# A change to a kernel

A Trainium2 kernel in Tile for eight cores. Each change is traced through the code before it is run; then its result is given, and at the end why.

## The inputs

From the reference program:

~~~python
kernel_name = 'mk_recurrent_d2_jaxref_r4_41cfc6'
~~~

The reference program's inputs, by name, type and shape, before any split over the cores:

~~~text
L0_attn_x: bfloat16 [4, 1024, 256]
L0_attn_qkv_w: bfloat16 [256, 768]
L0_attn_qkv_b: bfloat16 [768]
L0_attn_proj_w: bfloat16 [256, 256]
L0_attn_proj_b: bfloat16 [256]
L0_attn_rel_bias: bfloat16 [127, 16]
L0_ffn_w_router: bfloat16 [256, 32]
L0_ffn_w_gate: bfloat16 [32, 256, 256]
L0_ffn_w_up: bfloat16 [32, 256, 256]
L0_ffn_w_down: bfloat16 [32, 256, 256]
L1_attn_Wq: bfloat16 [256, 256]
L1_attn_bq: bfloat16 [256]
L1_attn_Wk: bfloat16 [256, 256]
L1_attn_bk: bfloat16 [256]
L1_attn_Wv: bfloat16 [256, 256]
L1_attn_bv: bfloat16 [256]
L1_ffn_Wg: bfloat16 [256, 8]
L1_ffn_bg: bfloat16 [8]
L1_ffn_W1: bfloat16 [8, 256, 1024]
L1_ffn_b1: bfloat16 [8, 1024]
L1_ffn_W2: bfloat16 [8, 1024, 256]
L1_ffn_b2: bfloat16 [8, 256]
~~~

## The kernel

This version passes the check below. Parts that the changes do not touch are left out, as marked.

~~~python
from contextlib import ExitStack
import numpy as np
import ml_dtypes
import concourse.bass as bass
import concourse.tile as tile
from concourse import mybir
from concourse.replica_groups import get_dma_mask_from_physical, logical_to_physical_core_id
F32 = mybir.dt.float32
BF = mybir.dt.bfloat16
U32 = mybir.dt.uint32
AF = mybir.ActivationFunctionType
OP = mybir.AluOpType
AX = mybir.AxisListType
GROUPS = [list(range(8))]
NB = 129
def input_shard_spec():
    ax = ("core_a", "core_b", "hbm")
    return {
        "L0_attn_x": (("core_a", "core_b"), "hbm", None),
        "L0_ffn_w_gate": (ax, None, None),
        "L0_ffn_w_up": (ax, None, None),
        "L0_ffn_w_down": (ax, None, None),
    }
def _consts():
    bf = ml_dtypes.bfloat16
    p = np.arange(128)
    ident = np.eye(128)
    ustrict = (p[:, None] < p[None, :]).astype(np.float64)
    uincl = (p[:, None] <= p[None, :]).astype(np.float64)
    nlow = -(p[:, None] >= p[None, :]).astype(np.float64)
    ones = np.ones((128, 128))
    seg = np.tile((np.arange(128) % 32 != 0)[None, :], (128, 1))
    iorow = np.repeat(np.arange(192)[None, :], 128, 0)
    ca = np.concatenate([ident, ones, iorow], 1).astype(bf)
    seg8 = np.tile((np.arange(64) % 8 != 0)[None, :], (128, 1))
    cb = np.concatenate([ustrict, uincl, nlow, seg, seg8], 1).astype(bf)
# ... lines 37 to 50 left out
    iota32 = np.tile(1.0 * ex, (128, 1))
    B1 = np.tile(1024.0 * e4 + 128 * core, (128, 1))
    B2 = np.tile(4096.0 + 32 * e4 - 128 - 1024 * e4, (128, 1))
    coef = np.tile(128.0 - 32 * np.arange(4), (128, 1))
    col = np.tile(np.arange(32.0), (128, 1))
    pp = p[:, None].astype(np.float64)
    mh = np.tile(np.array([-0.5] * 4 + [0.5, -1.0, 0, 0]), (128, 1))
# ... lines 58 to 60 left out
    cval = np.tile((np.arange(8) // 2)[None, :], (128, 1))
# ... lines 62 to 73 left out
    def __init__(self, tc, engine):
        self._tc, self._engine = tc, engine
    def __getattr__(self, name):
        fn = getattr(self._engine, name)
        return lambda *a, **k: self._tc.keep_in_program_order(fn(*a, **k))
def kernel(tc, ins, outs):
    nc = tc.nc
    V, S, G, PE = (_InOrder(tc, e) for e in (nc.vector, nc.scalar, nc.gpsimd, nc.tensor))
    SP = nc.sync
# ... lines 83 to 90 left out
    x2_d = nc.dram_tensor("x2_d", [4, 128, 256], BF)
    hsel_d = nc.inline_tensor(hsel_np, name="hsel")
    y_all = nc.dram_tensor("y_all", [5, 8, 128, 256], BF)
    x_all = nc.dram_tensor("x_all", [128, 8, 1024], BF)
# ... lines 95 to 99 left out
    ):
        pb = l0ps.enter_context(tc.psum_pool(name="pb", bufs=2))
        def T(name, shape, dt=F32, tag=None):
            return sb.tile(shape, dt, name=name, tag=tag or name)
        def P1(shape=(128, 512), dt=F32):
            return pg.tile(list(shape), dt, name="pg1", tag="pg1")
        def P2(shape=(128, 1024), dt=F32):
            return pb.tile(list(shape), dt, name="pb1", tag="pb1")
        def AG(dst, src, pattern, stream, sizes=None):
            with tc.collective(replica_groups=GROUPS, shared_outs=[dst], sems=1, stream=stream) as cc:
                (recv,) = cc.sems
                inc = cc.remote_dma_broadcast_einops(dst, src, remote_sem=recv, repeat=pattern)
                cc.wait_inc(recv, inc, acquire=[dst])
# ... lines 113 to 135 left out
        def hold(inst, after, why):
            tc.add_manual_dep(
                inst.ins, after.ins.name, mybir.DependencyInfo(mybir.DependencyClass.Sync, mybir.DependencyReason.DATA), reason=why
            )
# ... lines 140 to 147 left out
        whr = T("whr", [128, 3, 2, 256], BF)
        bhr = T("bhr", [3, 256], BF)
        wg1 = T("wg1", [128, 2, 8], BF)
        bg1 = T("bg1", [1, 8], BF)
        b1r = T("b1r", [64, 128], BF)
        b2r = T("b2r", [8, 256], BF)
        it512 = T("it512", [128, 512], mybir.dt.int16)
# ... lines 155 to 157 left out
        def load_l0(after, which):
            for t, n in which:
                if n in ("gate", "up", "down"):
                    i = SP.dma_start(out=t[:].rearrange("p e k f -> p (e k) f"), in_=ins["L0_ffn_w_" + n][:, :, :].rearrange("e (k p) f -> p (e k) f", p=128))
                elif n == "w":
                    i = SP.dma_start(out=t[:], in_=ins["L0_attn_proj_w"][:, :].rearrange("(k p) e -> p k e", p=128))
                else:
                    i = SP.dma_start(out=t[:], in_=ins["L0_attn_proj_b"][:].unsqueeze(0))
                hold(i, after, "behind the routing exchange")
        def loads(after, items, depth):
            chain = [after] * depth
            for o, i in items:
                d = SP.dma_start(out=o, in_=i)
                hold(d, chain[-depth], "a few loads in flight")
                chain.append(d)
        def w12_(es):
            r = []
            for e in es:
                r.append((W1[:, e], ins["L1_ffn_W1"][e].rearrange("(k p) f -> p k f", p=128)))
                r.append((W2[:, e], ins["L1_ffn_W2"][e].rearrange("(t p) d -> p t d", p=128)))
            return r
        def load_l1(after):
            items = [(cf[:], cf_d[:, :])]
            items += [(whr[:, i], ins["L1_attn_W" + n][:, :].rearrange("(k p) d -> p k d", p=128)) for i, n in enumerate("qkv")]
            items.append((wg1[:], ins["L1_ffn_Wg"][:, :].rearrange("(k p) e -> p k e", p=128)))
            items.append((it512[:], it_d[:, :]))
            items += [(bhr[i : i + 1, :], ins["L1_attn_b" + n][:].unsqueeze(0)) for i, n in enumerate("qkv")]
            items.append((b1r[:], ins["L1_ffn_b1"][:, :].rearrange("e (t p) -> (e t) p", p=128)))
            items.append((bg1[:], ins["L1_ffn_bg"][:].unsqueeze(0)))
            items.append((b2r[:], ins["L1_ffn_b2"][:, :]))
            loads(after, items, 6)
        ident, ones, iorow, io192 = ca[:, 0:128], ca[:, 128:256], ca[:, 256:384], ca[:, 256:448]
        ustr, uinc, nlow, seg = (cb[:, 128 * i : 128 * i + 128] for i in range(4))
        iota32, B1, B2 = cs[:, 0:32], cs[:, 32:64], cs[:, 64:96]
# ... lines 192 to 194 left out
        myexp, prior, carsel = pc[:, 0:4], pc[:, 4:12], pc[:, 12:20]
        mm, tp = PE.matmul, PE.transpose
        vB = T("vB", [128, 8, 8, 2, 17], BF)
        G.memset(vB[:], 0.0)
# ... lines 199 to 203 left out
        G.tensor_copy(out=bias[:], in_=relT[:, ::-1, :].rearrange("q j h -> q h j"))
        i2 = T("i2", [64, 2, 64], BF)
        for w in range(2):
            G.tensor_copy(out=i2[:, w, :], in_=ident[0:64, 0:64])
        def transpose_all(src, nm, tag=None):
            dst = T(nm, [128, 2, 512], BF, tag=tag)
            for k in range(2):
                pt = P1((128, 1024), BF)
                for c in range(4):
                    tp(out=pt[:, c * 128 : c * 128 + 128], in_=src[:, c, k * 128 : k * 128 + 128], identity=ident)
                (S.copy if k else V.tensor_copy)(out=dst[:, k, :], in_=pt[:, 0:512])
            return dst
        junk = T("junk", [128, 512], BF)
# ... lines 217 to 220 left out
        def spin(n):
            jt = P1()
            for _ in range(n):
                mm(jt[:], junk[:, 0:128], junk[:], start=True, stop=True)
        spin(3)
        S.activation(out=warm[:], in_=one512[:, 0:1], func=AF.Sqrt)
# ... lines 227 to 238 left out
        V.tensor_copy(out=whl[:, :, 0, :], in_=wcn[:])
        V.tensor_tensor(out=whl[:, :, 1, :], in0=wcn[:], in1=whl[:, :, 0, :], op=OP.subtract)
        xT = T("xT", [128, 2, 512], BF)
        for k in range(2):
            pt = P1((128, 1024), BF)
            for c in range(4):
                tp(out=pt[:, c * 128 : c * 128 + 128], in_=x_sb[:, c, k * 128 : k * 128 + 128], identity=ident)
            (V.tensor_copy if k == 0 else S.copy)(out=xT[:, k, :], in_=pt[:, 0:512])
        iox = T("iox", [128, 128, 32], BF)
        def fill_iox(q):
            S.copy(out=iox[:, :, 8 * q : 8 * q + 8], in_=iorow.unsqueeze(2).to_broadcast([128, 128, 8]))
        fill_iox(0)
        for c in range(2, 4):
# ... lines 252 to 268 left out
        V.tensor_copy(out=pay[:], in_=ix8[:, :, 0])
        ev = T("ev", [128, 8, 4])
        spin(3)
        with tc.collective(replica_groups=GROUPS, shared_outs=[ev[:]], sems=1, stream="idx") as cc:
# ... lines 273 to 276 left out
            fill_iox(2)
            V.reciprocal(out=rs1[:], in_=rs1[:])
            xn = T("xn", [128, 4, 256], BF)
            for c in range(4):
                xn_last = V.tensor_scalar(xn[:, c, :], x_sb[:, c, :], mv1[:, c, 0:1], rs1[:, c : c + 1], OP.subtract, OP.mult)
            load_l0(xn_last, ((wg, "gate"), (wu, "up")))
            B432 = [128, 4, 32]
            oh = T("oh", B432, BF)
# ... lines 285 to 291 left out
        with tc.collective(replica_groups=GROUPS, shared_outs=[x_all[:, :, :]], sems=1, stream="xall") as cc:
# ... lines 293 to 295 left out
            pt = P1((128, 1024), BF)
            tp(out=pt[:, 0:6], in_=bq6[:], identity=ident[0:6, 0:6])
            V.tensor_scalar(bcol[:, 0:2], pt[:, 0:2], 0.25, None, OP.mult)
            V.tensor_copy(out=bcol[:, 2:6], in_=pt[:, 2:6])
# ... lines 300 to 306 left out
            def qk(m, o):
                pp_ = P1()
                cc_ = slice(o + m * 128, o + m * 128 + 128)
                for k in range(2):
                    mm(pp_[:], wqkv[:, k, cc_], xnT[:, k, :], start=(k == 0), stop=(k == 1))
                if o == 0:
                    S.activation(out=qT[:, m, :], in_=pp_[:], func=AF.Identity, scale=0.25, bias=bcol[:, m : m + 1])
                else:
                    S.activation(out=kT[:, m, :], in_=pp_[:], func=AF.Identity, bias=bcol[:, 2 + m : 3 + m])
            def kmask(engine, m, hs):
                ks = kT[:, m, :].rearrange("p (w k) -> p w k", w=8)
                for h in hs:
                    if engine is S:
                        S.activation(out=kM[:, m, :, h, :], in_=ks, func=AF.Copy, scale=hmask[:, h : h + 1])
                    else:
                        engine.tensor_scalar(kM[:, m, :, h, :], ks, hmask[:, h : h + 1], None, OP.mult)
# ... lines 323 to 325 left out
            MB = T("MB", [128, 2, 4, 32], BF)
            M = T("M", E3, BF)
# ... lines 328 to 341 left out
            pg3 = posg[:, 0:128].rearrange("p (e j) -> p e j", e=4)
            V.scalar_tensor_tensor(out=MB[:, 0], in0=pg3, scalar=160.0, in1=M[:], op0=OP.is_lt, op1=OP.mult)
            V.scalar_tensor_tensor(out=MB[:, 1], in0=pg3, scalar=128.0, in1=MB[:, 0], op0=OP.is_ge, op1=OP.mult)
            R2 = T("R2", E3)
# ... lines 346 to 352 left out
            RH = T("RH", [128, 2, 2, 4, 32], BF)
# ... lines 354 to 370 left out
            pay2 = T("pay2", [128, 32])
            S.copy(out=pay2[:], in_=posp[:, 128:160])
            lposp = T("lposp", B432)
            S.copy(out=lposp[:], in_=posp[:, 0:128].rearrange("p (c e) -> p c e", c=4))
            spin(3)
            kmask(V, 0, (0, 1, 2))
# ... lines 377 to 414 left out
        def v_proj(wq):
            pp_ = P1()
            for w in range(4):
                ww = 4 * wq + w
                for h2 in range(2):
                    o_ = pp_[64 * h2 : 64 * h2 + 64, w * 128 : w * 128 + 128]
                    for k in range(2):
                        mm(o_, xnT[:, k, 64 * ww : 64 * ww + 64], wv4[:, k, h2], start=(k == 0), stop=(k == 1))
            for h2 in range(2):
                ps = slice(64 * h2, 64 * h2 + 64)
                S.copy(out=vB[ps, 4 * wq : 4 * wq + 4, :, h2, 0:16], in_=pp_[ps, :].rearrange("p (w a d) -> p w a d", w=4, a=8))
        bpp = T("bpp", [1, 256], BF)
        sO = T("sO", [128, 4, 256], BF)
        aoT = T("aoT", [128, 2, 512], BF)
        aob = T("aob", [128, 4, 256], BF)
# ... lines 430 to 437 left out
                for w2 in range(2):
                    w = 2 * pr + w2
                    mm(
                        sl[64 * w2 : 64 * w2 + 64, :],
                        qT[:, m, 64 * w : 64 * w + 64],
                        kM[:, m, w].rearrange("p h k -> p (h k)"),
                        start=True,
                        stop=False,
                    )
                mm(sl, i2[:].rearrange("p a b -> p (a b)"), bias[:, 8 * m : 8 * m + 8, :].rearrange("p h k -> p (h k)"), start=False, stop=True)
            if reduce:
                a_smx(pr)
        def a_smx(pr):
            sp = at[pr]["sp"]
            smx = wk.tile([128, 16], BF, name="smx", tag="smx")
            with nc.allow_low_precision("softmax is invariant to the shift; bf16 max"):
                V.tensor_reduce(out=smx[:], in_=sp[:].rearrange("p (h k) -> p h k", h=16), axis=AX.X, op=OP.max, negate=True)
            at[pr]["smx"] = smx
        def a_max(pr):
            sp, smx = at[pr]["sp"], at[pr]["smx"]
            ptm = P1((128, 1024), BF)
            tp(out=ptm[0:16, 0:128], in_=smx[:], identity=ident)
            mT = wk.tile([16, 128], BF, name="mT", tag="mT")
            V.tensor_copy(out=mT[:], in_=ptm[0:16, 0:128])
            at[pr]["mT"] = mT
        def a_exp(pr):
            sp, mT = at[pr]["sp"], at[pr]["mT"]
            for m in range(2):
                mm(sp[:, 512 * m : 512 * m + 512], mT[:], hsel[:, 512 * m : 512 * m + 512], start=False, stop=True, skip_group_check=True)
            pe_ = wk.tile([128, 1024], BF, name="pe_", tag="pe_")
            S.activation(out=pe_[:], in_=sp[:], func=AF.Exp)
            at[pr]["pe"] = pe_
        def a_tr(pr, on_act=False):
            pe_ = at[pr]["pe"]
            pt = P1((128, 1024), BF)
            for hp in range(8):
                tp(out=pt[:, hp * 128 : hp * 128 + 128], in_=pe_[:, hp * 128 : hp * 128 + 128], identity=ident)
            pT = wk.tile([128, 1024], BF, name="pT", tag="pT")
            (S.copy if on_act else V.tensor_copy)(out=pT[:], in_=pt[:])
            at[pr]["pT"] = pT
        def a_av(pr):
            pT = at[pr]["pT"]
            op_ = P1()
            for w2 in range(2):
                w = 2 * pr + w2
                for hp in range(8):
                    mm(
                        op_[64 * w2 : 64 * w2 + 64, hp * 34 : hp * 34 + 34],
                        pT[:, hp * 128 + 64 * w2 : hp * 128 + 64 * w2 + 64],
                        vB[:, w, hp].rearrange("p a b -> p (a b)"),
                        start=True,
                        stop=True,
                    )
            o3 = op_[:, 0:272].rearrange("p (h d) -> p h d", h=16)
            rc = wk.tile([128, 16], F32, name="rc", tag="rc")
            V.reciprocal(out=rc[:], in_=o3[:, :, 16])
            V.tensor_tensor(
                out=aob[:, pr, :].rearrange("p (h d) -> p h d", h=16),
                in0=o3[:, :, 0:16],
                in1=rc[:].unsqueeze(2).to_broadcast([128, 16, 16]),
                op=OP.mult,
            )
        def a_aoT(pr):
            pt2 = P1((128, 1024), BF)
            for k in range(2):
                tp(out=pt2[:, k * 128 : k * 128 + 128], in_=aob[:, pr, k * 128 : k * 128 + 128], identity=ident)
            S.copy(out=aoT[:, :, pr * 128 : pr * 128 + 128], in_=pt2[:, 0:256].rearrange("p (k n) -> p k n", k=2))
        def a_out(pr):
            pp_ = P1()
            for k in range(2):
                mm(pp_[:, 0:256], aoT[:, k, pr * 128 : pr * 128 + 128], wp[:, k, :], start=(k == 0), stop=False)
            mm(pp_[:, 0:256], one512[:, 0:128], bpp[:], start=False, stop=True)
            S.mul(out=sO[:, pr, :], in_=pp_[:, 0:256], mul=0.5)
        WF = T("WF", [128, 3, 2, 258], BF)
        bF = T("bF", [128, 3, 258], BF)
        bhT = T("bhT", [128, 2, 3], BF)
        def wfreq(i):
            for m in range(2):
                pp_ = P1()
                for k in range(2):
                    mm(pp_[:, 0:258], whr[:, i, k, m * 128 : m * 128 + 128], fwd[:, k, :], start=(k == 0), stop=(k == 1))
                S.copy(out=WF[:, i, m, :], in_=pp_[:, 0:258])
            pp_ = P1()
            for k in range(2):
                mm(pp_[:, 0:258], bhT[:, k, i : i + 1].to_broadcast([128, 128]), fwd[:, k, :], start=(k == 0), stop=(k == 1))
            S.activation(out=bF[:, i, :], in_=pp_[:, 0:258], func=AF.Copy, scale=1.0 / 128)
        xgT = T("xgT", [128, 2, 4, 160], BF)
        y_sb = T("y_sb", [128, 5, 256], BF)
        hx = T("hx", [128, 4, 2, 160], BF)
        def x_tr(t, on_act=False):
            cp = S.copy if on_act else V.tensor_copy
            pt = P1((128, 1024), BF)
            for k in range(2):
                tp(out=pt[:, k * 128 : k * 128 + 128], in_=xg[:, t, k * 128 : k * 128 + 128], identity=ident)
            if t == 4:
                cp(out=xgT[:, :, :, 128:160], in_=pt[:, 0:256].rearrange("p (k e n) -> p k e n", k=2, e=4))
            else:
                cp(out=xgT[:, :, t, 0:128], in_=pt[:, 0:256].rearrange("p (k n) -> p k n", k=2))
        fu = {}
        def f_up(e, gate_now=True):
            for f in range(2):
                gu2 = P1()
                gp, up = gu2[:, 0:160], gu2[:, 160:320]
                for w, pp_ in ((wg, gp), (wu, up)):
                    for k in range(2):
                        mm(pp_, w[:, e, k, f * 128 : f * 128 + 128], xgT[:, k, e, :], start=(k == 0), stop=(k == 1))
                th = wk.tile([128, 160], F32, name="th", tag="th")
                S.activation(out=th[:], in_=gp, func=AF.Tanh, scale=0.5)
                fu[e, f] = gp, up, th
            if gate_now:
                f_gate(e)
        def f_gate(e):
            for f in range(2):
                gp, up, th = fu[e, f]
                gu = wk.tile([128, 160], F32, name="gu", tag="gu")
                V.scalar_tensor_tensor(out=gu[:], in0=th[:], scalar=1.0, in1=gp, op0=OP.add, op1=OP.mult)
                V.scalar_tensor_tensor(out=hx[:, e, f, :], in0=gu[:], scalar=0.5, in1=up, op0=OP.mult, op1=OP.mult)
        def f_down(e):
            yp = P1()
            for f in range(2):
                mm(yp[:, 0:256], hx[:, e, f, 0:128], wd[:, e, f, :], start=(f == 0), stop=(f == 1))
            S.copy(out=y_sb[:, e, :], in_=yp[:, 0:256])
        gpos = T("gpos", [128, 4])
        hidx = T("hidx", [128, 4], U32)
        hp = T("hp", [128, 4])
        hr = T("hr", [128, 4])
        pbm = T("pbm", [128, 32, 8])
        G.tensor_tensor(
            out=pbm[:], in0=ecnt[:].rearrange("p r e -> p e r"), in1=prior.unsqueeze(1).to_broadcast([128, 32, 8]), op=OP.mult
        )
        for n in (4, 2, 1):
            G.tensor_tensor(out=pbm[:, :, 0:n], in0=pbm[:, :, 0:n], in1=pbm[:, :, n : 2 * n], op=OP.add)
        G.tensor_tensor(out=lposp[:], in0=lposp[:], in1=pbm[:, :, 0].unsqueeze(1).to_broadcast(B432), op=OP.add)
        def land():
            V.tensor_tensor(out=tmp[:], in0=oh[:], in1=lposp[:], op=OP.mult)
            V.tensor_reduce(out=gpos[:], in_=tmp[:], axis=AX.X, op=OP.add)
            V.tensor_scalar(hp[:], gpos[:], 159.0, None, OP.min)
            V.scalar_tensor_tensor(out=hr[:], in0=hp[:], scalar=128.0, in1=b2s[:], op0=OP.is_ge, op1=OP.mult)
            V.tensor_tensor(out=b1s[:], in0=hp[:], in1=b1s[:], op=OP.add)
            V.tensor_tensor(out=hidx[:], in0=hr[:], in1=b1s[:], op=OP.add)
        v_proj(0)
        a_scores(0, between=5)
        a_scores(1, False)
        lm = T("lm", B432)
        V.tensor_tensor(out=lm[:], in0=lg, in1=mx8[:, :, 0:1].to_broadcast(B432), op=OP.subtract)
        a_max(0)
        x_tr(4, True)
        x_tr(0, True)
        a_smx(1)
        a_exp(0)
        x_tr(1)
        f_up(0, False)
        spin(2)
        x_tr(2, True)
        f_gate(0)
        a_max(1)
        f_up(1)
        x_tr(3, True)
        f_up(2)
        f_down(0)
        f_up(3)
        f_down(1)
        a_exp(1)
        a_tr(0)
        land()
        f_down(2)
        f_down(3)
        yo = P1()
        for f in range(2):
            for e in range(4):
                mm(yo[32 * e : 32 * e + 32, 0:256], hx[:, e, f, 128:160], wd[:, e, f, :], start=(f == 0), stop=(f == 1))
        ylast = S.copy(out=y_sb[:, 4, :], in_=yo[:, 0:256])
        loads(ylast, w12_((0, 1))[1:], 1)
        ydst = [y_all[t, :, :, :] for t in range(5)]
        with tc.collective(replica_groups=GROUPS, shared_outs=ydst, sems=1, stream="y") as cc:
            (recv,) = cc.sems
            inc = 0
            for t in range(5):
                inc += cc.remote_dma_broadcast_einops(ydst[t], y_sb[:, t, :], remote_sem=recv, repeat="R p f -> S R p f")
            a_scores(2)
            zs = T("zs", [128, 4])
            for c in range(4):
                S.activation(out=lm[:, c, :], in_=lm[:, c, :], func=AF.Exp, scale=rs1[:, c : c + 1], accum_out=zs[:, c : c + 1])
            v_proj(1)
            a_scores(3, False)
            a_max(2)
            a_smx(3)
            a_exp(2)
            a_tr(1)
            pp_ = P1()
            for k in range(2):
                mm(pp_[0:1, 0:256], bvc[:, k : k + 1], wp[:, k, :], start=(k == 0), stop=(k == 1))
            V.tensor_tensor(out=bpp[:], in0=pp_[0:1, 0:256], in1=bp[:], op=OP.add)
            a_max(3)
            a_av(0)
            a_tr(2, True)
            a_exp(3)
            a_av(1)
            a_aoT(0)
            a_av(2)
            a_tr(3)
            a_aoT(1)
            a_out(0)
            a_aoT(2)
            a_out(1)
            a_av(3)
            gate = T("gate", [128, 4])
            V.reciprocal(out=gate[:], in_=zs[:])
            ge = T("ge", [128, 4])
            V.scalar_tensor_tensor(out=ge[:], in0=gpos[:], scalar=160.0, in1=gate[:], op0=OP.is_lt, op1=OP.mult)
            a_out(2)
            a_aoT(3)
            a_out(3)
            pt = P1((128, 1024), BF)
            for k in range(2):
                tp(out=pt[:, 4 * k : 4 * k + 3], in_=bhr[:, k * 128 : k * 128 + 128], identity=ident[0:3, 0:3])
            bh_ps = pt
            b1T = T("b1T", [128, 64])
            pt = P1((128, 1024), BF)
            tp(out=pt[:, 0:64], in_=b1r[:], identity=ident[0:64, 0:64])
            b1_ps = pt
            cc.wait_inc(recv, inc, acquire=ydst)
        yt = T("yt", [128, 4, 256], BF, tag="relT")
        yrows = y_all[:, :, :, :].rearrange("t r p d -> (t r p) d")
        for c in range(4):
            ygat = G.indirect_dma_start(
                out=yt[:, c, :], out_offset=None, in_=yrows, in_offset=bass.IndirectOffsetOnAxis(ap=hidx[:, c : c + 1], axis=0)
            )
        loads(ygat, w12_((2, 3, 4)), 3)
        x2 = T("x2", [128, 4, 256], tag="wg")
        xn2 = T("xn2", [128, 4, 256], BF, tag="qT")
        x2T = T("x2T", [128, 2, 512], BF, tag="kT")
        bst = T("bst", [128, 4, 6])
        mv2 = T("mv2", [128, 4, 2])
        rs2 = T("rs2", [128, 4])
        r4 = T("r4", [128, 4, 256], tag="OHs")
        u2 = T("u2", [128, 4, 256], tag="wu")
        th2 = T("th2", [128, 4, 256], tag="wd")
        def x2_a(c):
            r = r4[:, c, :]
            V.scalar_tensor_tensor(out=r, in0=yt[:, c, :], scalar=ge[:, c : c + 1], in1=xn[:, c, :], op0=OP.mult, op1=OP.add)
            S.activation(out=th2[:, c, :], in_=r, func=AF.Tanh, scale=0.5)
            G.tensor_tensor(out=u2[:, c, :], in0=r, in1=sO[:, c, :], op=OP.mult)
        def x2_b(cs):
            for c in cs:
                V.scalar_tensor_tensor(out=u2[:, c, :], in0=th2[:, c, :], scalar=1.0, in1=u2[:, c, :], op0=OP.add, op1=OP.mult)
            for c in cs:
                V.tensor_tensor(out=x2[:, c, :], in0=u2[:, c, :], in1=x_sb[:, c, :], op=OP.add)
            for c in cs:
                V.bn_stats(out=bst[:, c, :], in_=x2[:, c, :])
            for c in cs:
                V.bn_aggr(out=mv2[:, c, :], in_=bst[:, c, :])
            cc_ = slice(cs[0], cs[-1] + 1)
            G.tensor_scalar(rs2[:, cc_], mv2[:, cc_, 1], 1e-5, None, OP.add)
            G.tensor_tensor(out=rs2[:, cc_], in0=rs2[:, cc_], in1=mh[:, 0 : len(cs)], op=OP.pow)
        def x2_c(c):
            cc_ = slice(c, c + 1)
            V.tensor_scalar(xn2[:, c, :], x2[:, c, :], mv2[:, cc_, 0], rs2[:, cc_], OP.subtract, OP.mult)
            pt = P1((128, 1024), BF)
            for k in range(2):
                tp(out=pt[:, k * 128 : k * 128 + 128], in_=xn2[:, c, k * 128 : k * 128 + 128], identity=ident)
            return S.copy(out=x2T[:, :, c * 128 : c * 128 + 128], in_=pt[:, 0:256].rearrange("p (k n) -> p k n", k=2))
        for c in range(4):
            x2_a(c)
        S.copy(out=bhT[:], in_=bh_ps[:, 0:8].rearrange("p (k n) -> p k n", k=2)[:, :, 0:3])
        S.copy(out=b1T[:], in_=b1_ps[:, 0:64])
        wfreq(0)
        x2_b((0, 1))
        x2_b((2, 3))
        wfreq(1)
        spin(4)
        x2_c(0)
        x2_c(1)
        xrow = [nc.scalar.dma_start(out=x2_d[0:2, :, :].rearrange("c p d -> p c d"), in_=xn2[:, 0:2, :])]
        wfreq(2)
        spin(4)
        x2_c(2)
        x2_last = x2_c(3)
        xrow.append(nc.scalar.dma_start(out=x2_d[2:4, :, :].rearrange("c p d -> p c d"), in_=xn2[:, 2:4, :]))
        loads(x2_last, w12_((5,)), 3)
        f = T("f", [128, 4, 3, 2, NB], BF, tag="vB")
        hr_ = T("hr_", [128, 4, 5, NB], tag="kM")
        mag, raw = hr_[:, :, 0:3, :], hr_[:, :, 3:5, :]
        xk = T("xk", [128, 4, 2, NB], BF, tag="aob")
        sqs = {1: T("sq1", [128, 3, 2, NB], F32, tag="wu"), 2: T("sq2", [128, 3, 2, NB], F32, tag="wd")}
        s1 = T("s1", [128, 4, 256], BF, tag="wd")
        def cmul(dst, a, b, conj):
            ta = wk.tile([128, 2, NB], F32, name="ta", tag="th")
            tb = wk.tile([128, 2, NB], F32, name="tb", tag="gu")
            V.tensor_tensor(out=ta[:], in0=a, in1=b, op=OP.mult)
            V.tensor_tensor(out=tb[:, 0, :], in0=a[:, 0, :], in1=b[:, 1, :], op=OP.mult)
            V.tensor_tensor(out=tb[:, 1, :], in0=a[:, 1, :], in1=b[:, 0, :], op=OP.mult)
            V.tensor_tensor(out=dst[:, 0, :], in0=ta[:, 0, :], in1=ta[:, 1, :], op=OP.add if conj else OP.subtract)
            V.tensor_tensor(out=dst[:, 1, :], in0=tb[:, 1, :], in1=tb[:, 0, :], op=OP.subtract if conj else OP.add)
        xk2 = lambda c: xk[:, c].rearrange("p a n -> p (a n)")
        def freq(c, i):
            pp_ = P1()
            for k in range(2):
                mm(pp_[:, 0:258], x2T[:, k, c * 128 : c * 128 + 128], WF[:, i, k, :], start=(k == 0), stop=False)
            mm(pp_[:, 0:258], ones, bF[:, i, :], start=False, stop=True)
            S.copy(out=f[:, c, i].rearrange("p a n -> p (a n)"), in_=pp_[:, 0:258])
            if c in (1, 2):
                S.activation(out=sqs[c][:, i].rearrange("p a n -> p (a n)"), in_=pp_[:, 0:258], func=AF.Square)
        def square(c, engine):
            sqs[c] = wk.tile([128, 3, 2, NB], F32, name="sq", tag="pe_")
            engine.tensor_tensor(out=sqs[c][:], in0=f[:, c], in1=f[:, c], op=OP.mult)
        def power(c):
            if c not in sqs:
                square(c, V)
            sq = sqs[c]
            V.tensor_tensor(out=mag[:, c], in0=sq[:, :, 0, :], in1=sq[:, :, 1, :], op=OP.add)
        def pairs(c):
            cmul(raw[:, c], f[:, c, 1], f[:, c, 2], False)
        def roots():
            mflat = mag[:].rearrange("p c b n -> p c (b n)")
            hold(S.activation(out=mflat, in_=mflat, func=AF.Sqrt), over, "after the conditional pass")
        def units(c):
            V.tensor_scalar(mag[:, c, 0:2, :], mag[:, c, 0:2, :], 1e-8, None, OP.add)
            V.scalar_tensor_tensor(out=mag[:, c, 1, :], in0=mag[:, c, 2, :], scalar=1e-8, in1=mag[:, c, 1, :], op0=OP.add, op1=OP.mult)
            V.reciprocal(out=mag[:, c, 1, :], in_=mag[:, c, 1, :])
            V.tensor_tensor(out=xk[:, c], in0=raw[:, c], in1=mag[:, c, 1, :].unsqueeze(1).to_broadcast([128, 2, NB]), op=OP.mult)
        def units_q(c):
            V.reciprocal(out=mag[:, c, 0, :], in_=mag[:, c, 0, :])
        tall = T("tall", [128, 8, 2])
        cd = T("cd", [128, 2, 2, 128], BF)
        def carry():
            totp = P1()
            for b in range(2):
                for c in range(4):
                    mm(totp[:, b : b + 1], xk2(c)[:, 128 * b : 128 * b + 128], ones[:, 0:1], start=(c == 0), stop=(c == 3))
            tot = T("tot", [128, 2])
            V.tensor_copy(out=tot[:], in_=totp[:, 0:2])
            AG(tall[:], tot[:], "R p f -> S p R f", "car")
        def carry_in():
            cm = T("cm", [128, 8, 2])
            G.tensor_tensor(out=cm[:], in0=tall[:], in1=carsel.unsqueeze(2).to_broadcast([128, 8, 2]), op=OP.mult)
            car = T("car", [128, 2])
            V.tensor_reduce(out=car[:], in_=cm[:].rearrange("p r b -> p b r"), axis=AX.X, op=OP.add)
            carh = T("carh", [128, 2], BF)
            carl = T("carl", [128, 2])
            V.tensor_copy(out=carh[:], in_=car[:])
            carf = T("carf", [128, 2])
            V.tensor_copy(out=carf[:], in_=carh[:])
            V.tensor_tensor(out=carl[:], in0=car[:], in1=carf[:], op=OP.subtract)
            for b in range(2):
                G.tensor_scalar(cd[:, b, 0, :], ident, carf[:, b : b + 1], None, OP.mult)
                G.tensor_scalar(cd[:, b, 1, :], ident, carl[:, b : b + 1], None, OP.mult)
        ob = {}
        def unbind_a(c):
            cp = P1()
            mm(cp[:, 0:258], uinc, xk2(c), start=True, stop=False)
            for c2 in range(c):
                mm(cp[:, 0:258], ones, xk2(c2), start=False, stop=False)
            for b in range(2):
                for a in range(2):
                    mm(cp[:, 128 * b : 128 * b + 128], ones, cd[:, b, a, :], start=False, stop=(a == 1 and b == 1))
            o_ = wk.tile([128, 2, NB], BF, name="o_", tag="o_")
            oc = wk.tile([128, 2, NB], F32, name="oc", tag="r")
            cmul(oc[:], cp[:, 0:258].rearrange("p (a n) -> p a n", a=2), f[:, c, 0], True)
            V.tensor_tensor(out=o_[:], in0=oc[:], in1=mag[:, c, 0, :].unsqueeze(1).to_broadcast([128, 2, NB]), op=OP.mult)
            ob[c] = o_
        def unbind_b(c):
            of = ob[c][:].rearrange("p a n -> p (a n)")
            pt2 = P1((128, 1024), BF)
            for k in range(2):
                tp(out=pt2[:, k * 128 : k * 128 + 128], in_=of[:, k * 128 : k * 128 + 128], identity=ident)
            oT = wk.tile([128, 2, 128], BF, name="oT", tag="oT")
            V.tensor_copy(out=oT[:], in_=pt2[:, 0:256].rearrange("p (k n) -> p k n", k=2))
            ob[c] = oT
        def unbind_c(c):
            oT = ob[c]
            pp_ = P1()
            for k in range(2):
                mm(pp_[:, 0:256], oT[:, k, :], inv[:, k, :], start=(k == 0), stop=(k == 1))
            V.tensor_scalar(s1[:, c, :], pp_[:, 0:256], 0.5, None, OP.mult)
        glp = P1()
        gl = glp[:, 0:32].rearrange("p (c e) -> p c e", c=4)
        for c in range(4):
            for k in range(2):
                mm(gl[:, c, :], x2T[:, k, c * 128 : c * 128 + 128], wg1[:, k, :], start=(k == 0), stop=False)
            mm(gl[:, c, :], one512[:, 0:128], bg1[:], start=False, stop=True)
        l0ps.close()
        pa = l0ps.enter_context(tc.psum_pool(name="pa", bufs=1))
        B48 = [128, 4, 8]
        l1 = T("l1", B48)
        V.tensor_copy(out=l1[:], in_=gl)
        m8 = T("m8", B48)
        i8 = T("i8", B48, U32)
        for c in range(4):
            V.max(out=m8[:, c, :], in_=l1[:, c, :])
        for c in range(4):
            V.max_index(out=i8[:, c, :], in_max=m8[:, c, :], in_values=l1[:, c, :])
        pe1 = T("pe1", B48)
        V.tensor_tensor(out=pe1[:], in0=m8[:], in1=m8[:, :, 0:1].to_broadcast(B48), op=OP.subtract)
        S.activation(out=pe1[:], in_=pe1[:], func=AF.Exp)
        for i in range(3):
            freq(0, i)
        for i in range(3):
            freq(1, i)
        z1 = T("z1", [128, 4])
        V.tensor_reduce(out=z1[:], in_=pe1[:], axis=AX.X, op=OP.add)
        if2 = T("if2", [128, 4, 2])
        V.tensor_copy(out=if2[:], in_=i8[:, :, 0:2])
        den = T("den", [128, 4])
        V.tensor_scalar(den[:], pe1[:, :, 1], 1.0, None, OP.add)
        V.scalar_tensor_tensor(out=den[:], in0=z1[:], scalar=1e-8, in1=den[:], op0=OP.mult, op1=OP.add)
        V.reciprocal(out=den[:], in_=den[:])
        w12 = T("w12", [128, 4, 2])
        V.tensor_tensor(out=w12[:], in0=pe1[:, :, 0:2], in1=den[:].unsqueeze(2).to_broadcast([128, 4, 2]), op=OP.mult)
        E8 = [128, 8, 8]
        ifj = if2[:].rearrange("p c k -> p (c k)")
        M2 = T("M2", E8, BF)
        V.tensor_tensor(
            out=M2[:], in0=ifj.unsqueeze(1).to_broadcast(E8), in1=iota32[:, 0:8].unsqueeze(2).to_broadcast(E8), op=OP.is_equal
        )
        M2f = M2[:].rearrange("p e j -> p (e j)")
        sc2 = T("sc2", [128, 64], BF)
        V.tensor_tensor_scan(out=sc2[:], data0=seg8, data1=M2f, initial=0.0, op0=OP.mult, op1=OP.add)
        wj = w12[:].rearrange("p c k -> p (c k)")
        wh = T("wh", [128, 8], BF)
        wl = T("wl", [128, 8])
        V.tensor_copy(out=wh[:], in_=wj)
        V.tensor_tensor(out=wl[:], in0=wj, in1=wh[:], op=OP.subtract)
        RH2 = T("RH2", [128, 4, 8, 8], BF)
        V.tensor_tensor(out=RH2[:, 0], in0=M2[:], in1=cval.unsqueeze(1).to_broadcast(E8), op=OP.mult)
        G.tensor_scalar(RH2[:, 1], M2[:], p1v, None, OP.mult)
        ok = [T("ok0", B48), T("ok1", B48)]
        for k in range(2):
            hot = M2[:].rearrange("p e (c k) -> p k c e", k=2)[:, k]
            G.tensor_tensor(out=ok[k][:], in0=hot, in1=w12[:, :, k : k + 1].to_broadcast(B48), op=OP.mult)
        cwb = T("cwb", B48, BF)
        G.tensor_tensor(out=cwb[:], in0=ok[0][:], in1=ok[1][:], op=OP.add)
        square(0, G)
        V.tensor_tensor(out=RH2[:, 2], in0=M2[:], in1=wh[:].unsqueeze(1).to_broadcast(E8), op=OP.mult)
        V.tensor_tensor(out=RH2[:, 3], in0=M2[:], in1=wl[:].unsqueeze(1).to_broadcast(E8), op=OP.mult)
        posq = P1()
        mm(posq[:, 0:64], nlow, M2f, start=True, stop=False)
        mm(posq[:, 0:64], ones, sc2[:], start=False, stop=True)
        pm = T("pm", E8)
        V.scalar_tensor_tensor(
            out=pm[:], in0=posq[:, 0:64].rearrange("p (e j) -> p e j", e=8), scalar=255.0, in1=M2[:], op0=OP.min, op1=OP.mult
        )
        row2 = T("row2", [128, 8])
        V.tensor_reduce(out=row2[:], in_=pm[:].rearrange("p e j -> p j e"), axis=AX.X, op=OP.add)
        lostb = T("lostb", [128, 8], BF)
        V.tensor_scalar(lostb[:], row2[:], 192.0, None, OP.is_ge)
        cwo = T("cwo", B48)
        lostk = lostb[:].rearrange("p (c k) -> p c k", c=4)
        for k in range(2):
            G.tensor_tensor(out=ok[k][:], in0=ok[k][:], in1=lostk[:, :, k : k + 1].to_broadcast(B48), op=OP.mult)
        G.tensor_tensor(out=cwo[:], in0=ok[0][:], in1=ok[1][:], op=OP.add)
        OH2 = T("OH2", [128, 8, 192], BF, tag="OHs")
        for j in range(8):
            V.tensor_scalar(OH2[:, j, :], io192, row2[:, j : j + 1], None, OP.is_equal)
        for i in range(3):
            freq(2, i)
        freq(3, 0)
        nlp = P1()
        mm(nlp[0:1, 0:8], ones[:, 0:1], lostb[:], start=True, stop=True)
        nlost = T("nlost", [1, 1], mybir.dt.int32)
        with nc.allow_low_precision("a count"):
            V.tensor_reduce(out=nlost[:], in_=nlp[0:1, 0:8], axis=AX.X, op=OP.add)
        slp = P1()
        RJ = lambda j: RH2[:].rearrange("p q e j -> p (q e) j")[:, :, j]
        for j in range(8):
            mm(slp[:, 0:32], OH2[:, j, 0:128], RJ(j), start=(j == 0), stop=(j == 7))
        for j in range(8):
            for h in range(2):
                mm(slp[64 * h : 64 * h + 64, 32:64], OH2[:, j, 128:192], RJ(j), start=(j == 0), stop=(j == 7))
        sl = T("sl", [128, 2, 4, 8])
        V.tensor_copy(out=sl[:].rearrange("p a q e -> p (a q e)"), in_=slp[:, 0:64])
        tv = T("tv", [128, 12])
        ws = T("ws", [128, 12])
        V.scalar_tensor_tensor(out=tv[:, 0:8], in0=sl[:, 0, 0], scalar=128.0, in1=sl[:, 0, 1], op0=OP.mult, op1=OP.add)
# ... lines 912 to 930 left out
        PT = [PTt[0][:, i] for i in range(4)] + [PTt[1 + i // 2][:, i % 2] for i in range(8)]
        PT = {t: PT[n] for n, t in enumerate(order)}
        def place(t):
            V.tensor_scalar(PT[t], it512[:], tv[:, t : t + 1], None, OP.is_equal)
# ... lines 935 to 937 left out
        pt = P1((128, 1024), BF)
        for c in range(4):
            tp(out=pt[0:8, c * 128 : c * 128 + 128], in_=cwb[:, c, :], identity=ident)
        S.copy(out=cwT[:], in_=pt[0:8, 0:512])
        acc = pa.tile([128, 1024], F32, name="acc", tag="acc")
        for b in range(2):
# ... lines 944 to 947 left out
        def g_tr(t):
            pt = P1((128, 1024), BF)
            for k in range(2):
                tp(out=pt[:, k * 128 : k * 128 + 128], in_=xg2[:, t, k * 128 : k * 128 + 128], identity=ident)
            if t < 8:
                V.tensor_copy(out=x2g[:, :, t, 0:128], in_=pt[:, 0:256].rearrange("p (k n) -> p k n", k=2))
            else:
                e = 2 * (t - 8)
                V.tensor_copy(out=x2g[:, :, e : e + 2, 128:192], in_=pt[:, 0:256].rearrange("p (k e n) -> p k e n", k=2, e=2))
        def up(e):
            hTs[e] = T("hT", [128, 8, 192], BF, tag=("wqkv", "whr")[e % 2])
            for q in range(4):
                pp_ = P1()
                for f2 in range(2):
                    ft = 2 * q + f2
                    for k in range(2):
                        mm(pp_[:, 192 * f2 : 192 * f2 + 192], W1[:, e, k, ft * 128 : ft * 128 + 128], x2g[:, k, e, :], start=(k == 0), stop=(k == 1))
                for f2 in range(2):
                    ft = 2 * q + f2
                    S.activation(out=hTs[e][:, ft, :], in_=pp_[:, 192 * f2 : 192 * f2 + 192], func=AF.Gelu_apprx_tanh, bias=b1T[:, e * 8 + ft : e * 8 + ft + 1])
        def evac(t, yp, on_dve=False):
            y_ = wk.tile([128, 256], BF, name="y2", tag=("y2", "y2", "y2t")[t // 4])
            if on_dve:
                V.tensor_scalar(y_[:], yp, ws[:, t : t + 1], None, OP.mult)
            else:
                S.activation(out=y_[:], in_=yp, func=AF.Copy, scale=ws[:, t : t + 1])
            yb[t] = y_
        def down(e, on_dve=False):
            yA = py.tile([128, 256], F32, name="yA", tag="yA")
            for ft in range(8):
                mm(yA[:], hTs[e][:, ft, 0:128], W2[:, e, ft, :], start=(ft == 0), stop=(ft == 7))
            evac(e, yA[:], on_dve)
        def tails(b, on_dve=False):
            yB = py.tile([128, 256], F32, name="yB", tag="yB")
            for ft in range(8):
                for h in range(2):
                    e = 2 * b + h
                    mm(yB[64 * h : 64 * h + 64, :], hTs[e][:, ft, 128:192], W2[:, e, ft, :], start=(ft == 0), stop=(ft == 7))
            evac(8 + b, yB[:], on_dve)
        def combine(t, last=False):
            for c in range(4):
                mm(ac(c), PT[t][:, c * 128 : c * 128 + 128], yb[t][:], start=False, stop=False)
        def overflow():
            ET = mybir.EngineType
            n = nc.values_load(nlost[0:1, 0:1], engines=(ET.PE, ET.Activation), min_val=0, max_val=1024)
            with tc.If(n > 0):
                for e in range(8):
                    for c in range(4):
                        hO = T("hO", [128, 8, 128], BF, tag="whr")
                        y_ = T("yO", [128, 256], BF, tag="wqkv")[:]
                        for q in range(2):
# ... lines 999 to 1003 left out
                            for f4 in range(4):
                                ft = 4 * q + f4
                                S.activation(out=hO[:, ft, :], in_=pp_[:, 128 * f4 : 128 * f4 + 128], func=AF.Gelu_apprx_tanh, bias=b1T[:, e * 8 + ft : e * 8 + ft + 1])
                        yo = P1()
                        for ft in range(8):
                            mm(yo[:, 0:256], hO[:, ft, :], W2[:, e, ft, :], start=(ft == 0), stop=(ft == 7))
                        last = S.activation(out=y_, in_=yo[:, 0:256], func=AF.Copy, scale=cwo[:, c, e : e + 1])
                        mm(ac(c), ident, y_, start=False, stop=False)
            return last
        py = l0ps.enter_context(tc.psum_pool(name="py", bufs=1))
        tiles = lambda b: (2 * b, 8 + b, 2 * b + 1)
        over = overflow()
        hold(S.activation(out=warm[:], in_=one512[:, 0:1], func=AF.Sqrt), over, "after the conditional pass")
# ... lines 1017 to 1024 left out
        V.tensor_tensor(out=ws[:, 0:8], in0=sl[:, 0, 2], in1=sl[:, 0, 3], op=OP.add)
# ... lines 1026 to 1080 left out
        for c in range(4):
            th3 = wk.tile([128, 256], F32, name="th2", tag="th2")
            S.activation(out=th3[:], in_=ac(c), func=AF.Tanh, scale=0.5)
            u = wk.tile([128, 256], F32, name="u", tag="gu")
            S.copy(out=u[:], in_=ac(c))
            r = wk.tile([128, 256], BF, name="r3", tag="r")
            V.scalar_tensor_tensor(out=r[:], in0=th3[:], scalar=1.0, in1=u[:], op0=OP.add, op1=OP.mult)
# ... lines 1088 to 1092 left out
        with tc.collective(replica_groups=GROUPS, shared_outs=odst, sems=4, stream="out") as cc:
            POOL = [mybir.EngineType.Pool]
            def rank0(arm):
                return logical_to_physical_core_id(arm.logical - arm.logical % 8, arm.node_id_4)
            def mask(arm, r):
                mine = logical_to_physical_core_id(arm.logical - arm.logical % 8 + r, arm.node_id_4)
                return get_dma_mask_from_physical(mine, rank0(arm))
# ... lines 1100 to 1116 left out
~~~

## The check

Each version is built for the chip and then run in the instruction-level simulator with its race detector on. The run must end, and the outputs must be finite and agree with the reference within bounds. A version can fail by a data race, a semaphore race, a deadlock, NaN or inf, wrong values, a read of memory that it has not written, or a refusal by the build. The simulator fills memory that was never written with NaN and refuses most reads of bytes that still belong to an earlier tile. Tile gives a tile its slot at its first write; tiles of one tag take their slots in the order in which the code first writes them, while other ready work may be reordered; a deadlock over slots is found when the kernel is built.

## Change 1, to the kernel above

~~~diff
--- before.py
+++ after.py
@@ -635,27 +635,6 @@
             a_av(1)
             a_aoT(0)
             a_av(2)
-            a_tr(3)
-            a_aoT(1)
-            a_out(0)
-            a_aoT(2)
-            a_out(1)
-            a_av(3)
-            gate = T("gate", [128, 4])
-            V.reciprocal(out=gate[:], in_=zs[:])
-            ge = T("ge", [128, 4])
-            V.scalar_tensor_tensor(out=ge[:], in0=gpos[:], scalar=160.0, in1=gate[:], op0=OP.is_lt, op1=OP.mult)
-            a_out(2)
-            a_aoT(3)
-            a_out(3)
-            pt = P1((128, 1024), BF)
-            for k in range(2):
-                tp(out=pt[:, 4 * k : 4 * k + 3], in_=bhr[:, k * 128 : k * 128 + 128], identity=ident[0:3, 0:3])
-            bh_ps = pt
-            b1T = T("b1T", [128, 64])
-            pt = P1((128, 1024), BF)
-            tp(out=pt[:, 0:64], in_=b1r[:], identity=ident[0:64, 0:64])
-            b1_ps = pt
             cc.wait_inc(recv, inc, acquire=ydst)
         yt = T("yt", [128, 4, 256], BF, tag="relT")
         yrows = y_all[:, :, :, :].rearrange("t r p d -> (t r p) d")
@@ -697,12 +676,33 @@
             for k in range(2):
                 tp(out=pt[:, k * 128 : k * 128 + 128], in_=xn2[:, c, k * 128 : k * 128 + 128], identity=ident)
             return S.copy(out=x2T[:, :, c * 128 : c * 128 + 128], in_=pt[:, 0:256].rearrange("p (k n) -> p k n", k=2))
-        for c in range(4):
-            x2_a(c)
-        S.copy(out=bhT[:], in_=bh_ps[:, 0:8].rearrange("p (k n) -> p k n", k=2)[:, :, 0:3])
-        S.copy(out=b1T[:], in_=b1_ps[:, 0:64])
+        gate = T("gate", [128, 4])
+        V.reciprocal(out=gate[:], in_=zs[:])
+        ge = T("ge", [128, 4])
+        V.scalar_tensor_tensor(out=ge[:], in0=gpos[:], scalar=160.0, in1=gate[:], op0=OP.is_lt, op1=OP.mult)
+        a_tr(3)
+        a_aoT(1)
+        a_out(0)
+        a_aoT(2)
+        x2_a(0)
+        x2_a(1)
+        a_out(1)
+        a_av(3)
+        a_out(2)
+        x2_a(2)
+        a_aoT(3)
+        x2_b((0, 1))
+        a_out(3)
+        x2_a(3)
+        pt = P1((128, 1024), BF)
+        for k in range(2):
+            tp(out=pt[:, 4 * k : 4 * k + 3], in_=bhr[:, k * 128 : k * 128 + 128], identity=ident[0:3, 0:3])
+        S.copy(out=bhT[:], in_=pt[:, 0:8].rearrange("p (k n) -> p k n", k=2)[:, :, 0:3])
+        b1T = T("b1T", [128, 64])
+        pt = P1((128, 1024), BF)
+        tp(out=pt[:, 0:64], in_=b1r[:], identity=ident[0:64, 0:64])
+        S.copy(out=b1T[:], in_=pt[:, 0:64])
         wfreq(0)
-        x2_b((0, 1))
         x2_b((2, 3))
         wfreq(1)
         spin(4)
~~~

### Trace

1. The diff, in its order.
 - Hunk 1 takes out of the `stream="y"` collective: `a_tr(3)`, `a_aoT(1)`, `a_out(0)`, `a_aoT(2)`, `a_out(1)`, `a_av(3)`, `gate`/`ge`, `a_out(2)`, `a_aoT(3)`, `a_out(3)`, and the transposes of `bhr` and `b1r` with their `P1` tiles `bh_ps` and `b1_ps`. Tiles touched include `pT`, `aob`, `aoT`, `sO`, `gate`, `ge`, `b1T`, and PSUM tag `pg1`.
 - Hunk 2 removes the loop `for c in range(4): x2_a(c)` and the two late `S.copy` evacuations. It puts the moved calls after the gather, mixed with `x2_a(0..3)` and `x2_b((0, 1))`. Tiles touched: `r4` (tag `OHs`), `th2` (`wd`), `u2` (`wu`), `x2` (`wg`), `bst`, `mv2`, `rs2`, `bhT`, `b1T`.
 - The old `x2_b((0, 1))` after `wfreq(0)` goes. No new buffer, shape or semaphore appears.

2. The collective. After the change its body ends `a_av(2)` then `cc.wait_inc(recv, inc, acquire=ydst)`. The count is still formed by the untouched loop: five broadcasts add to `inc`, and the wait asks for that sum. Could the removed block have carried a wait that the collective needs? Its instructions read, among others, `pe_`, `vB`, `aob`, `wp`, `zs`, `gpos`, `bhr` and `b1r`; none reads `y_all` or touches `recv`. The send source `y_sb` is written by `f_down` and `ylast`, above the `with`. The semaphore count is therefore unaffected.

3. The gather. `G.indirect_dma_start(out=yt[:, c, :], ...)` reads `hidx`, made by `land()` before the collective. It needs nothing from the moved block. `yt` has tag `relT`; the moved calls use `bias`, not `relT`, and only in `a_scores`, which did not move. This closes.

4. `gate` and `ge`. `zs` is written by four `S.activation(..., accum_out=zs[:, c : c + 1])` inside the collective. `V.reciprocal(out=gate[:], in_=zs[:])` comes later, then `ge`, and only then `x2_a(0)`, which reads `ge[:, c : c + 1]`. Writers precede readers.

5. The attention chain for pair 3. `a_tr(3)` takes `at[3]["pe"]`, set by `a_exp(3)`, which stays above. `a_av(3)` takes `at[3]["pT"]` from `a_tr(3)`, earlier in the new text. `a_aoT(3)` follows `a_av(3)`, and `a_out(3)` follows `a_aoT(3)`. For pairs 1 and 2: `a_av(1)` and `a_av(2)` ran in the collective, so `a_aoT(1)` and `a_aoT(2)` read written `aob`. `a_out(0)` uses `aoT` columns 0..127 from `a_aoT(0)`, which stays. `bpp` is written before `a_av(0)`. All present.

6. `x2_a(c)` against `a_out(c)`. The two lines that meet are
 `S.mul(out=sO[:, pr, :], in_=pp_[:, 0:256], mul=0.5)` in `a_out(pr)`, and
 `G.tensor_tensor(out=u2[:, c, :], in0=r, in1=sO[:, c, :], op=OP.mult)` in `x2_a(c)`.
 Does each `a_out(c)` come before `x2_a(c)`? The new order, call by call:
 - `a_out(0)` writes `sO[:, 0]`; `a_aoT(2)`; `x2_a(0)` reads `sO[:, 0]`: written.
 - `x2_a(1)` reads `sO[:, 1]`. The only `a_out` called so far is `a_out(0)`. The next line is `a_out(1)`, so the write follows the read.
 - `a_out(1)` writes `sO[:, 1]`; `a_av(3)`; `a_out(2)` writes `sO[:, 2]`; `x2_a(2)` reads it: written.
 - `a_out(3)` then `x2_a(3)`: written.
 So the read of `sO[:, 1, :]` precedes its only printed write.

7. Can some other write fill those 128 x 256 bf16 values first? `sO = T("sO", [128, 4, 256], BF)` has its own tag `sO`. The printed text writes it only in `a_out`, with `pr` as index, and no memset of it is printed. The tile gets its slot with the write of `sO[:, 0]` by `a_out(0)`; that write covers 512 bytes of the 2048 per partition. Bytes 512 to 1023, chunk 1, are untouched.
 Could reordering put `a_out(1)` ahead? The tracker sees a read and then a write of the same bytes and records write-after-read: `S.mul` must wait for the GpSimd read. The read stays first on every schedule, so this is an ordered access and not a data race.

8. What is in those bytes. With a tag of its own, chunk 1 of `sO` has no earlier tile of that tag; the simulator's fill, NaN, stands there. Then `u2[:, 1]` = r * NaN = NaN. `x2_b((0, 1))` multiplies it by (`th2` + 1), adds `x_sb`, and passes it through `V.bn_stats` and `V.bn_aggr`. `mv2[:, 1]`, `rs2[:, 1]` and `xn2[:, 1]` become NaN for all 128 tokens of chunk 1. They go on into `x2T`, where the sums over tokens in `carry` and the router logits take them up. Nothing on that path replaces the value.

9. Could a deadlock at build come first? The new write-after-read makes ScalarE's `S.mul` for pair 1 wait for GpSimd's `x2_a(1)`, which waits for VectorE's `r`, which waits for the gather. On ScalarE the instructions ahead are the two `Tanh` of `x2_a`, which need only `r`. On VectorE, `a_av(3)` comes after `r` for c = 1. The chain runs one way: gather, V, G, S.
 Slots: `OHs`, `wu`, `wd` are taken by `r4`, `u2`, `th2`. The experts' last uses of `wu` and `wd` are `f_up(3)` and the `yo` loop, above the collective; the printed calls among the moved ones use none of these tags. `x2` takes `wg`, last read in `f_up(3)`. No cycle is visible.

10. PSUM tiles. Formerly `bh_ps` and `b1_ps` were held across the collective's end until ScalarE read them; now each is evacuated right after its transpose. The copy for `bhT` takes `pt[:, 0:8]` viewed as 2 x 4, then `0:3`, so columns 0..2 and 4..6, exactly those written with `4 * k : 4 * k + 3`. Column 3 and column 7 are not read. `b1T` is 64 columns, written by a [64,128] transpose. `wfreq(0)` comes after `bhT`. Pressure on `pg1` falls.

11. `x2_b((0, 1))` early. It needs `th2` and `u2` for chunks 0 and 1, both written by `x2_a(0)` and `x2_a(1)` above. `x2_b((2, 3))` still follows `x2_a(3)`. Engines and operands are as before: GpSimd's operands `r`, `sO`, `mv2`, `rs2` and `mh` are not PSUM tiles, which matters because the Trainium skill's PSUM page bars GpSimd from PSUM. Order is sound apart from chunk 1's input.

12. Weighing. The fault of steps 6 to 8 holds on every schedule: `x2_a(1)` consumes `sO[:, 1]` one call before `a_out(1)` makes it. Its cause is a read of never-written bytes. As no earlier tile owned them under that tag, the expected sign is the NaN fill entering GpSimd's multiply rather than a refused read. Reporting it as an uninitialised read is the nearest alternative. No race, deadlock or build refusal was found ahead of it. The forecast is a failure by NaN.

Verdict before the run: it produces NaN or inf (chance of passing: 3 in 100).

### Result

The version read memory that it had not written, or went out of bounds.

~~~text
concourse.bass_interp.WorkerFailure: Worker process crashed during simulation: 1 (exit code 1), 2 (exit code 1), 4 (exit code 1), 5 (exit code 1), 6 (exit code 1), 7 (exit code 1), 8 (exit code 1)
Worker 1 raised RuntimeError: Attempt to read data for sbuf tensor sO_442 (id: 77) accessed memory that's uninitialized
(The other workers' errors are in this exception's `raised`, and on stderr.)
~~~

## Trying a fix

Step 6 found this fault. Worker 1's tensor `sO_442` (id: 77) is the `sO` whose chunk 1, 128 x 256, `x2_a(1)` reads one call before `a_out(1)` writes it. Exchanging those two calls supplies the missing write and keeps the interleaving.

~~~diff
--- before.py
+++ after.py
@@ -686,6 +686,6 @@
         a_aoT(2)
         x2_a(0)
+        a_out(1)
         x2_a(1)
-        a_out(1)
         a_av(3)
         a_out(2)
~~~

Each `x2_a(c)` now follows its `a_out(c)`, so all four chunks of `sO` are written before GpSimd reads them. `a_out(1)` needs only `aoT` columns 128 to 255, `wp` and `bpp`, all made earlier. No tile, count or semaphore is added, and the write-after-read of chunk 1 disappears. The remaining risk is a second fault hidden by the first, likely in slots or PSUM tiles around the moved calls; none is visible in the printed lines. Chance of passing: 92 in 100.

The patched version passed the check.

The run confirms that the exchange cures the fault; the patched version was not run on a chip. It gives up one part of the interleaving: `x2_a(1)`'s `Tanh` now stands behind `a_out(1)`'s `S.mul` on ScalarE. For this fault, any place for `x2_a(1)` after `a_out(1)` and before `x2_b((0, 1))` would also do; only the exchange was run. The forecast's "needs only `aoT` columns 128 to 255, `wp` and `bpp`" is false: `a_out` also reads `one512[:, 0:128]`.

## Why change 1 failed

Tile keeps the dependencies of the order in which the code is written: a read written above its producer is recorded as coming before it, and the late write waits for the early read. Before the change every `a_out` stood inside the collective, ahead of the `x2_a` loop, which protected all four chunks.

A chip would be harmed (not run): GpSimd would multiply whatever bytes lay in that chunk into `u2`.

The trace in hindsight. The fault was found, but the sign of failure forecast was not right. Step 6 decided it.

Step 12 is false in "the NaN fill entering GpSimd's multiply rather than a refused read": the simulator refused the read itself, so the NaN path of step 8 was not reached.

Step 3 is false in "the moved calls use `bias`": none of them does.

Step 9 is false in "the instructions ahead are the two `Tanh`": five moved or new ScalarE instructions precede the second `S.mul`, namely the copies of `a_aoT(1)` and `a_aoT(2)`, the `S.mul` of `a_out(0)` and two `Tanh`.

Step 9's claim for `OHs` rests on left-out lines. The patched version, which takes the same slots in the same order, built and passed.

To carry over. When calls that each handle one chunk are interleaved by hand, list for every chunk index the call that writes it and the call that reads it, because tracked dependencies keep a read that is written before its producer in that wrong place.
